# A change to a kernel

A Trainium2 kernel in raw Bass. Each change is traced through the code before it is run; then its result is given, and at the end why.

## The inputs

From the reference program:

~~~python
kernel_name = 'mk_gnn_resnorm_d4_gnn_r32_8e0280'
~~~

The reference program's inputs, by name, type and shape:

~~~text
x: float32 [3125, 256]
src: int32 [53125]
dst: int32 [53125]
edge_attr_128: float32 [53125, 128]
edge_type_16: int32 [53125]
L0_gnn_W1: float32 [256, 128]
L0_gnn_a1: float32 [1, 256]
L0_gnn_W2: float32 [256, 128]
L0_gnn_a2: float32 [1, 256]
L1_gnn_relvectors: float32 [16, 256]
L1_gnn_w_ih: float32 [768, 256]
L1_gnn_w_hh: float32 [768, 256]
L1_gnn_b_ih: float32 [768]
L1_gnn_b_hh: float32 [768]
L2_gnn_W: float32 [256, 256]
L2_gnn_b: float32 [256]
L2_gnn_mag_w: float32 [1, 256]
L2_gnn_mag_b: float32 [1]
L2_gnn_attn_w: float32 [1, 512]
L3_gnn_Wq1: float32 [256, 256]
L3_gnn_bq1: float32 [256]
L3_gnn_Wk1: float32 [256, 256]
L3_gnn_bk1: float32 [256]
L3_gnn_Wv1: float32 [256, 256]
L3_gnn_bv1: float32 [256]
L3_gnn_We1: float32 [128, 256]
L3_gnn_be1: float32 [256]
L3_gnn_Ws1: float32 [256, 256]
L3_gnn_bs1: float32 [256]
L3_gnn_Wq2: float32 [256, 256]
L3_gnn_bq2: float32 [256]
L3_gnn_Wk2: float32 [256, 256]
L3_gnn_bk2: float32 [256]
L3_gnn_Wv2: float32 [256, 256]
L3_gnn_bv2: float32 [256]
L3_gnn_We2: float32 [128, 256]
L3_gnn_be2: float32 [256]
L3_gnn_Ws2: float32 [256, 256]
L3_gnn_bs2: float32 [256]
~~~

## The kernel

This version passes the check below. Parts that the changes do not touch are left out, as marked.

~~~python
from contextlib import ExitStack
import concourse.bass as bass
from concourse import mybir
F32 = mybir.dt.float32
I32 = mybir.dt.int32
BF16 = mybir.dt.bfloat16
ALU = mybir.AluOpType
ACT = mybir.ActivationFunctionType
AX = mybir.AxisListType.X
P = 128
N, F = 3125, 256
E = 53125
NT = -(-N // P)
# ... lines 14 to 22 left out
ET = 440
# ... lines 24 to 26 left out
EU = -(-E // P)
TU = EU // J
HB = 8
NH = ET // HB
NHU = EU // HB
NB = 16
NBT = EA // NB
CELLS = NB + 2
ACW = 272
LHW = 260
KVW = 256 + LHW
# ... lines 38 to 43 stand in the diff
NREL = 16
def last_of_batch(r):
    return r % PB == PB - 1 or r == PAIRS - 1
def window_no(r):
    return r // PB * (PB + 1) + r % PB
def pairs_behind(t):
    return t // 2 if t % 2 == 0 and t // 2 % PB else t // 2 + 1
# ... lines 51 to 57 left out
def graph_layers(nc, a, out):
    ctx = ExitStack()
    with ctx:
        def sb(name, shape, dt=F32):
            return ctx.enter_context(nc.sbuf_tensor(name, shape, dt))
        def held(scope, name, shape, dt=F32):
            return scope.enter_context(nc.sbuf_tensor(name, shape, dt))
# ... lines 65 to 85 left out
        place_tab = dram("place_tab", [NH, P, HB * P], BF16)
        t_tab = dram("t_tab", [2, EA], I32)
        bu_tab = dram("bu_tab", [EU], I32)
# ... lines 89 to 110 left out
        turn_i = sb("turn_i", [1, PAIRS], I32)
        not_first = sb("not_first", [P, NBT])
        small = sb("small", [P, 3, 16, GRP])
        we = sb("we", [ED, F])
# ... lines 115 to 127 stand in the diff
        def credit(eng, signal, n):
            eng.sem_inc(signal, n)
        def group(t, i):
# ... lines 131 to 133 left out
        def bc_last(ap, n):
            return ap.unsqueeze(2).broadcast_to([P, GRP, n])
        def tile_ints(row, t0, n, eng, top):
            return nc.values_load_multi_w_load_instructions(row[0:1, t0:t0 + n], engines=[eng], min_val=0, max_val=top,
                                                            skip_runtime_bounds_check_because="made from the sorted destinations")[1]
        def turns(r0, n):
            return nc.values_load_multi_w_load_instructions(turn_i[0:1, r0:r0 + n], engines=[mybir.EngineType.PE], min_val=0, max_val=1,
                                                            skip_runtime_bounds_check_because="a comparison's result")[1]
        def last_ints(n, top):
            return nc.values_load_multi_w_load_instructions(last_i[0:1, n:n + 1], engines=[mybir.EngineType.SP], min_val=0, max_val=top,
# ... lines 144 to 148 left out
        iota_r = held(first_layers, "iota_r", [P, NREL])
# ... lines 150 to 159 left out
        relr = held(early, "relr", [NREL, F])
        tables1 = ctx.enter_context(ExitStack())
        srcU = held(tables1, "srcU", [P, EU], I32)
        dlocU = held(tables1, "dlocU", [P, EU])
        typU = held(tables1, "typU", [P, EU])
        in_first = held(tables1, "in_first", [P, EU])
        in_next = held(tables1, "in_next", [P, EU])
        blockU_i = held(tables1, "blockU_i", [1, EU], I32)
# ... lines 168 to 179 left out
        def start_up():
# ... lines 181 to 186 left out
            with ExitStack() as scope:
# ... lines 188 to 219 left out
                with nc.Block() as block:
                    @block.sync
                    def _(sp):
# ... lines 223 to 236 left out
                        sp.dma_start(U[:, :], pk_tab[0:EU * P].rearrange("(p e) -> p e", e=J * P)).then_inc(u_in, 16)
# ... lines 238 to 248 left out
                        sp.dma_start(blockU_i[0:1, :], bu_tab[:].unsqueeze(0)).then_inc(u_back, 16)
# ... lines 250 to 255 left out
                    def _(pool):
                        nc.gpsimd.iota(iota_n[:, :], pattern=[[1, P]], base=0, channel_multiplier=0, allow_small_or_imprecise_dtypes=True)
                        nc.gpsimd.iota(iota_p[:, :], pattern=[[1, 1]], base=0, channel_multiplier=1, allow_small_or_imprecise_dtypes=True)
                        nc.gpsimd.iota(iota_r[:, :], pattern=[[1, NREL]], base=0, channel_multiplier=0, allow_small_or_imprecise_dtypes=True)
# ... lines 260 to 266 left out
                        for n in range(2):
                            for lr in range(2):
                                nc.gpsimd.tensor_tensor(wprod[:, 2 * n + lr, :, :], w0[:, :, n * P:(n + 1) * P], bc_a[:, 2 * n + lr, :].unsqueeze(1).broadcast_to([P, 2, P]),
# ... lines 270 to 277 left out
                    def _(dve):
# ... lines 279 to 286 left out
                        step(nc.vector.tensor_tensor(pick[:, :, :], few.unsqueeze(1).broadcast_to([P, NT - 1, NT - 1]),
                                                     few.unsqueeze(2).broadcast_to([P, NT - 1, NT - 1]), ALU.is_equal))
# ... lines 289 to 320 left out
                        step(nc.vector.tensor_tensor(less_t[:, :, :], bc[:, 0:NT].unsqueeze(1).broadcast_to([TP, J, NT]),
                                                     tv[:, :].unsqueeze(2).broadcast_to([TP, J, NT]), ALU.is_le))
                        step(nc.vector.tensor_reduce(per_t[:, 0, :], less_t[:, :, :], AX, ALU.add))
                        step(nc.vector.tensor_tensor(less_t[:, :, :], less_t[:, :, :], bc[:, NT:2 * NT].unsqueeze(1).broadcast_to([TP, J, NT]), ALU.mult))
# ... lines 325 to 339 left out
                        step(nc.vector.scalar_tensor_tensor(by_tile, per_t[:, 0, :].unsqueeze(2).broadcast_to([TP, J, P]), -float(P), by_tile, ALU.mult, ALU.add))
# ... lines 341 to 404 left out
                    def _(act):
                        act.dma_start(w0[:, :, 0:P], a["L0_gnn_W1"].rearrange("(k p) f -> p k f", p=P)).then_inc(ld_w, 16)
                        act.dma_start(w0[:, :, P:F], a["L0_gnn_W2"].rearrange("(k p) f -> p k f", p=P)).then_inc(ld_w, 16)
                        for n, name in enumerate(("L0_gnn_a1", "L0_gnn_a2")):
                            act.dma_start(bc_a[:, 2 * n:2 * n + 2, :].rearrange("p a c -> p (a c)"), a[name].broadcast_to([P, F])).then_inc(ld_w, 16)
# ... lines 410 to 459 left out
        RA = 32
        WIN = 5
        def columns_in(bank):
            numbers = PS[bank][:, 0:P + NREL]
            nc.vector.tensor_copy(numbers[:, 0:P], iota_n[:, :])
            return numbers, nc.vector.tensor_copy(numbers[:, P:P + NREL], iota_r[:, :])
        def aggregate0():
            names = "lo_in0 lo_in1 lo_in2 lo_in3 oht_ready oh_ready z_terms z_ready w_ready rows_ready products added dve act".split()
            lo_in0, lo_in1, lo_in2, lo_in3, oht_ready, oh_ready, z_terms, z_ready, w_ready, rows_ready, products, added, dv, ac = [
# ... lines 469 to 476 left out
            c0 = Hf[0:1, 2 * per:2 * per + 2 * EA].rearrange("o (n t) -> o n t", n=2)
            ends = Hf[0:1, 2 * per + 2 * EA:2 * per + 3 * EA].bitcast(BF16).rearrange("o (n t) -> o n t", n=2)
            ccol, all_c = (Hf[:, 2 * per + 3 * EA + n * NBT:2 * per + 3 * EA + (n + 1) * NBT] for n in range(2))
# ... lines 480 to 486 stand in the diff
                with nc.Block() as block:
                    @block.gpsimd
                    def _(pool):
                        for t in range(ET):
                            if t >= RA:
                                pool.wait_ge(products, pairs_behind(t - RA))
                            nc.gpsimd.indirect_dma_start(out=grow[:, t % RA, :], out_offset=None, in_=h_tab,
                                                         in_offset=bass.IndirectOffsetOnAxis(ap=srcT[:, t:t + 1], axis=0)).then_inc(g_ready[t % RA], 16)
                    @block.sync
                    def _(sp):
# ... lines 497 to 520 left out
                        for g in range(NH + 4):
# ... lines 522 to 524 left out
                            if g < NH:
                                sp.dma_start(lo_b[:, g % 4, :], lo_tab[g * HB * P:(g + 1) * HB * P].unsqueeze(0).broadcast_to([P, HB * P])).then_inc(lo_in[g % 4], 16)
                            if g >= 8 and g % 6 == 2:
                                segments((g - 8) // 6)
                        for u in range(3):
                            sp.wait_ge(oht_out[u], (NH + 2 - u) // 3 * 16)
                    @block.vector
                    def _(dve):
                        step = Chain(dve, dv)
                        def one_hots_of_places(g):
                            dve.wait_ge(lo_in[g % 4], (g // 4 + 1) * 16)
                            if g >= 3:
                                dve.wait_ge(z_terms, g - 2)
# ... lines 538 to 546 stand in the diff
                            dve.wait_ge(z_terms, g + 1)
                            if g >= 2:
                                dve.wait_ge(w_ready, g - 1)
                            step(nc.vector.tensor_reduce(z[:, g % 2, :, :], PS[6 + g % 2][:, 0:HB * 6].rearrange("p (u a c) -> p u c a", u=HB, c=2), AX, ALU.add))
                            for t in range(g * HB, (g + 1) * HB):
                                dve.wait_ge(g_ready[t % RA], gathered(t, RA))
                            step(nc.vector.tensor_tensor(z[:, g % 2, :, :], z[:, g % 2, :, :], grow[:, s0:s0 + HB, F:F + 2], ALU.add))
                            nc.vector.scalar_tensor_tensor(z[:, g % 2, :, :], z[:, g % 2, :, :], 0.2, z[:, g % 2, :, :], ALU.mult, ALU.max).then_inc(z_ready, 1)
                        def add_to(block_of, bank, number):
                            if number > 0:
                                dve.wait_ge(added, number)
                            window = acc[:, ds(block_of, 1), 0:F + 2].rearrange("p a c -> p (a c)")
# ... lines 559 to 567 stand in the diff
                            nc.vector.tensor_tensor(nextB[0:R, some, 1:P], dB[0:R, some, 1:P], dB[0:R, some, 0:P - 1], ALU.is_equal)
                            nc.vector.tensor_tensor(nextB[R:2 * R, some, 1:P][:, :, ::-1], dB[R:2 * R, some, 1:P], dB[R:2 * R, some, 0:P - 1], ALU.is_equal)
                        def penalties(b):
# ... lines 571 to 601 left out
                        numbers, copied = columns_in(5)
                        step(copied)
                        for g in range(3):
                            one_hots_of_places(g)
# ... lines 606 to 622 stand in the diff
                                penalties(2 * (g - 23))
# ... lines 624 to 629 stand in the diff
                            s0 = g * HB % RA
                            act.wait_ge(z_ready, g + 1)
                            nc.scalar.activation(grow[:, s0:s0 + HB, F:F + 2], z[:, g % 2, :, :], ACT.Exp, scale=-1.0).then_inc(w_ready, 1)
                            act.wait_ge(w_ready, g + 1)
                            for u in range(HB):
                                for h in range(2):
                                    part = grow[:, s0 + u, h * P:(h + 1) * P]
                                    last = nc.scalar.activation(part, part, ACT.Copy, scale=grow[:, s0 + u, F + h:F + h + 1])
                                last.then_inc(rows_ready, 1)
                    @block.tensor
                    def _(pe):
                        def terms(g):
                            blocks = tile_ints(block_i, g * HB, HB, mybir.EngineType.PE, NT - 1)
# ... lines 643 to 645 left out
                            for u in range(HB):
                                mm = nc.tensor.matmul(PS[6 + g % 2][:, u * 6:(u + 1) * 6], ohT[:, g % 3, u * P:(u + 1) * P],
                                                      s_bf[:, ds(blocks[u], 1), :, :].rearrange("p b a c -> p (b a c)"), start=True, stop=True)
                            mm.then_inc(z_terms, 1)
                        def first(r):
                            t, n = 2 * r, window_no(r)
# ... lines 652 to 669 stand in the diff
                            if r % 4 == 0:
                                turn = turns(r, 4)
                            if r % PB == 0:
                                first(r)
                            if not last_of_batch(r):
                                first(r + 1)
                            second(r, turn[r % 4])
                            if r % 4 == 1 and r // 4 + 2 < NH:
                                terms(r // 4 + 2)
            gathers_done(ET, RA)
        def finish0():
# ... lines 681 to 683 left out
            with ExitStack() as scope:
# ... lines 685 to 691 left out
                with nc.Block() as block:
# ... lines 693 to 698 left out
                    def _(dve):
                        step = Chain(dve, dv)
                        def shares(i):
# ... lines 702 to 706 left out
                            step(nc.vector.tensor_tensor(r.rearrange("p n (h c) -> p n h c", h=2), group(acc, i)[:, :, 0:F].rearrange("p n (h c) -> p n h c", h=2),
                                                         rden.unsqueeze(3).broadcast_to([P, GRP, 2, P]), ALU.mult))
# ... lines 709 to 719 left out
                        for i in range(NG + 2):
# ... lines 721 to 726 left out
                            if i == 1:
# ... lines 728 to 730 left out
                                by_tile = PS[6][:, 0:EU].rearrange("q (j p) -> q j p", j=J)
# ... lines 732 to 734 left out
                    def _(pe):
# ... lines 736 to 740 left out
                        for j in range(J):
                            mm = nc.tensor.matmul(PS[6][:, j * TU:(j + 1) * TU], off_u[:, j:j + 1].broadcast_to([TU, P]), ident[0:TU, 0:TU], start=True, stop=True)
# ... lines 743 to 761 left out
                    def _(act):
# ... lines 763 to 770 left out
                        for i in range(NG + 1):
# ... lines 772 to 778 left out
                            if i == 1:
                                for n, table in enumerate((dlocU, srcU, typU)):
                                    act.wait_ge(u_ready, n + 1)
                                    nc.scalar.copy(table[:, :].rearrange("q (p j) -> q j p", j=J), PS[n + 1][:, 0:EU].rearrange("q (j p) -> q j p", j=J))
# ... lines 783 to 785 left out
                    def _(sp):
# ... lines 787 to 790 left out
                        for n in range(2):
                            sp.dma_start(bc_a2[:, n, :], a["L2_gnn_attn_w"][:, n * F:(n + 1) * F].broadcast_to([P, F])).then_inc(ld_x, 16)
                        sp.dma_start(bc_b2[:, 0:F], a["L2_gnn_b"].unsqueeze(0).broadcast_to([P, F])).then_inc(ld_x, 16)
                        sp.dma_start(bc_b2[:, F:F + 1], a["L2_gnn_mag_b"].unsqueeze(0).broadcast_to([P, 1])).then_inc(ld_x, 16)
# ... lines 795 to 797 left out
                        sp.dma_start(bc_t[:, :], a["L1_gnn_b_ih"].unsqueeze(0).broadcast_to([P, 768])).then_inc(ld_x, 16)
                        sp.dma_start(bc_b[:, :], a["L1_gnn_b_hh"].unsqueeze(0).broadcast_to([P, 768])).then_inc(ld_x, 16)
# ... lines 800 to 810 left out
        def aggregate1():
            a_in = [sem(f"a1_a_in{u}") for u in range(3)]
            aT_out = [sem(f"a1_aT_out{u}") for u in range(3)]
            names = "oh_ready products added at_ready at_taken fix_in fix_out dve".split()
# ... lines 815 to 825 stand in the diff
                aT = room_flat[:, 2 * F + 3 * HB * ED:2 * F + 3 * HB * (ED + P)].rearrange("p (u e) -> p u e", u=3)
                afix = held(scope, "afix", [P, ED])
                xT = held(scope, "xTh", [P, 2, 2, P])
# ... lines 829 to 831 left out
                with nc.Block() as block:
                    @block.gpsimd
                    def _(pool):
                        for t in range(EU):
                            if t >= RA:
                                pool.wait_ge(products, t - RA + 1)
                            nc.gpsimd.indirect_dma_start(out=grow[:, t % RA, 0:F], out_offset=None, in_=x_tab,
                                                         in_offset=bass.IndirectOffsetOnAxis(ap=srcU[:, t:t + 1], axis=0)).then_inc(g_ready[t % RA], 16)
                    @block.sync
                    def _(sp):
                        def load(g):
                            starts = tile_ints(start_i, g * HB, HB, mybir.EngineType.SP, E - P)
# ... lines 844 to 848 left out
                        for g in range(NH + 1):
                            if g + 1 < NH:
# ... lines 851 to 860 left out
                        sp.wait_ge(at_taken, 2 * NH + 1)
                        for u in range(3):
                            sp.wait_ge(aT_out[u], (NH + 2 - u) // 3 * 16)
# ... lines 864 to 868 left out
                    def _(dve):
                        def one_hots(g):
                            s0 = g * HB % RA
                            if g >= 2:
                                dve.wait_ge(products, (g - 1) * HB)
                            nc.vector.tensor_tensor(oh[:, g % 2, :, :], numbers[:, 0:P].unsqueeze(1).broadcast_to([P, HB, P]),
# ... lines 875 to 890 stand in the diff
                            step(nc.vector.tensor_tensor(wprod[:, 0, :], bc_b2[:, 0:F], bc_a2[:, n, :], ALU.mult))
                            step(nc.vector.tensor_reduce(bc_b2[:, F + 1 + n:F + 2 + n], wprod[:, 0, :], AX, ALU.add))
                        def take_hidden(n):
                            dve.wait_ge(gh_ready, n + 1)
                            if n >= 2:
                                dve.wait_ge(gh_out[n % 2], n // 2 * 16)
                            nc.vector.tensor_tensor(gh[:, n % 2, 0:512], PS[4][:, :], bc_t[:, 0:512], ALU.add)
# ... lines 898 to 904 stand in the diff
                            if g + 1 < NHU:
# ... lines 906 to 914 stand in the diff
                            act.wait_ge(at_ready, 2 * g + half + 1)
                            if g >= 3:
                                act.wait_ge(aT_out[g % 3], g // 3 * 16)
# ... lines 918 to 924 left out
                        act.wait_ge(at_ready, 2 * NH + 1)
                        act.wait_ge(aT_out[0], (NH + 2) // 3 * 16)
                        nc.scalar.copy(aT[:, 0, 0:P], PS[6][:, 0:P]).then_inc(at_taken, 1)
                    @block.tensor
                    def _(pe):
# ... lines 930 to 952 left out
                        for g in range(NHU):
                            pe.wait_ge(oh_ready, g + 1)
                            for u in range(HB):
                                t = g * HB + u
# ... lines 957 to 963 stand in the diff
                                    if u == 1:
                                        hidden_transposes(g // 2)
                                    elif u == 6:
                                        hidden_products(g // 2)
                                if g == NHU - 1 and u == 3:
                                    pe.wait_ge(fix_in, 16)
                                    pe.wait_ge(at_taken, 2 * NH)
                                    nc.tensor.transpose(PS[6][:, 0:P], afix[:, :], ident[:, :]).then_inc(at_ready, 1)
            gathers_done(EU, RA)
        def finish1():
# ... lines 974 to 982 left out
            with ExitStack() as scope:
                xT = held(scope, "xT1", [P, 2, 2, P])
                xT2 = held(scope, "xT2", [P, 2, 2, P])
                cT = H[0:NREL, :, 0:P]
# ... lines 987 to 998 left out
                with nc.Block() as block:
# ... lines 1000 to 1025 left out
                    def _(pe):
                        def counts(m):
                            if m >= 2:
                                pe.wait_ge(c_taken, m - 1)
                            for t in range(m * CB, min(NT, (m + 1) * CB)):
                                mm = nc.tensor.transpose(PS[6 + m % 2][0:NREL, t % CB * P:(t % CB + 1) * P], acc[:, t, F:F + NREL], ident[:, :])
# ... lines 1032 to 1040 left out
                        def products(t):
# ... lines 1042 to 1050 left out
                        def turn(s):
# ... lines 1052 to 1070 left out
                        for k in range(STEPS1):
                            if k + 1 < NT:
                                transposes(k + 1)
                            if k < NT:
                                products(k)
                            if k > NT + GRP and k - LAG2 < NT:
                                turn(k - LAG2)
                            if 0 <= k - LAG2 - 1 < NT:
                                project(k - LAG2 - 1)
                            if 0 <= k - LAG2 and k <= NT + GRP:
                                turn(k - LAG2)
                    @block.scalar
                    def _(act):
                        step = Chain(act, ac)
                        def take_counts(m):
                            act.wait_ge(c_ready, m + 1)
                            n = min(CB, NT - m * CB)
                            nc.scalar.copy(cT[:, m * CB:m * CB + n, :], PS[6 + m % 2][0:NREL, 0:n * P].rearrange("p (t c) -> p t c", t=n)).then_inc(c_taken, 1)
# ... lines 1089 to 1240 left out
        STEPS = PAIRS + LAG + 2
# ... lines 1242 to 1244 left out
        def softmax_at(p):
            b, k = (p // 8 - 1, p % 8) if p < PAIRS else (NBT - 1, p - PAIRS)
            return (b, k) if b >= 0 and k < 3 else None
        class RunningSoftmax:
# ... lines 1249 to 1299 left out
            def dve(self, dve, step, b, part):
# ... lines 1301 to 1304 left out
                elif part == 1:
# ... lines 1306 to 1309 left out
                    first = self.cells(self.back)[:, 0:heads, 0]
# ... lines 1311 to 1316 left out
                    step(nc.vector.tensor_tensor(self.fac[:, :], before, first, ALU.subtract))
# ... lines 1318 to 1338 left out
        def aggregate2():
            names = "oht_in0 oht_in1 oht_in2 oh_ready terms_ready sums_done rows_ready products added zeroed dve".split()
            oht_in0, oht_in1, oht_in2, oh_ready, terms_ready, sums_done, rows_ready, products, added, zeroed, dv = [
                sem("a2_" + n) for n in names]
            oht_in = (oht_in0, oht_in1, oht_in2)
            with ExitStack() as scope:
                grow = held(scope, "grow2", [P, R2, F + 2])
                oh = held(scope, "oh2", [P, 2, HB, P])
# ... lines 1347 to 1351 left out
                with nc.Block() as block:
                    @block.gpsimd
                    def _(pool):
                        for t in range(ET):
                            if t >= R2:
                                pool.wait_ge(products, t - R2 + 1)
# ... lines 1358 to 1366 left out
                    def _(dve):
                        step = Chain(dve, dv)
                        def one_hots(g):
                            if g >= 2:
                                dve.wait_ge(products, (g - 1) * HB)
                            nc.vector.tensor_tensor(oh[:, g % 2, :, :], numbers[:, 0:P].unsqueeze(1).broadcast_to([P, HB, P]),
                                                    dlocT[:, g * HB:(g + 1) * HB].unsqueeze(2).broadcast_to([P, HB, P]), ALU.is_equal).then_inc(oh_ready, 1)
                        def scores(g):
# ... lines 1375 to 1380 left out
                            nc.vector.tensor_tensor(al, al, grow[:, s0:s0 + HB, F + 1], ALU.add).then_inc(sums_done, 1)
                        def rescale(c, block_of_first):
                            dve.wait_ge(sm.fm_taken, c + 1)
                            if c > 0:
                                dve.wait_ge(added, c * NB)
                            part = acc[:, ds(block_of_first, 1), 0:F + 1].rearrange("p a c -> p (a c)")
                            nc.vector.tensor_tensor(part, part, sm.fm[:, :].broadcast_to([P, F + 1]), ALU.mult).then_inc(sm.rescaled, 1)
                            dve.wait_ge(sm.rescaled, c + 1)
                        def add_window(t, block_of):
                            dve.wait_ge(products, t + 1)
                            if t > 0:
                                dve.wait_ge(added, t)
                            window = acc[:, ds(block_of, 1), 0:F + 1].rearrange("p a c -> p (a c)")
                            nc.vector.tensor_tensor(window, window, PS[2 + t % WIN2][:, 0:F + 1], ALU.add).then_inc(added, 1)
                        sm.begin().then_inc(zeroed, 1)
                        dve.wait_ge(zeroed, 1)
                        numbers, copied = columns_in(6)
                        step(copied)
                        one_hots(0)
                        for b in range(SLOTS):
                            c = b - 2
                            for j in range(8):
                                if j % 4 == 0 and 2 * j < weighed(c):
                                    blocks = tile_ints(block_i, c * NB + 2 * j, HB, mybir.EngineType.DVE, NT - 1)
# ... lines 1405 to 1438 left out
                    def _(pe):
                        def terms(g):
                            blocks = tile_ints(block_i, g * HB, HB, mybir.EngineType.PE, NT - 1)
# ... lines 1442 to 1448 left out
                        for b in range(SLOTS):
                            c = b - 2
                            for j in range(8):
# ... lines 1452 to 1456 left out
                                for t in range(c * NB + 2 * j, c * NB + 2 * j + 2):
                                    if 2 * j < weighed(c):
# ... lines 1459 to 1461 left out
                                        if t >= WIN2:
                                            pe.wait_ge(added, t - WIN2 + 1)
                                        nc.tensor.matmul(PS[2 + t % WIN2][:, 0:F + 1], oh[:, t // HB % 2, t % HB, :], grow[:, t % R2, 0:F + 1],
                                                         start=True, stop=True).then_inc(products, 1)
            gathers_done(ET, R2)
        class Projection:
# ... lines 1468 to 1482 left out
            def load(self, sp):
                for n, letter in enumerate("qkvs"):
                    sp.dma_start(self.wq[:, :, n * F:(n + 1) * F], a[f"L3_gnn_W{letter}{self.layer}"].rearrange("(k p) f -> p k f", p=P)).then_inc(self.ld_w, 16)
                    sp.dma_start(self.b_all[:, n * F:(n + 1) * F], a[f"L3_gnn_b{letter}{self.layer}"].unsqueeze(0).broadcast_to([P, F])).then_inc(self.ld_w, 16)
                sp.dma_start(self.b_e[:, :], a[f"L3_gnn_be{self.layer}"].unsqueeze(0).broadcast_to([P, F])).then_inc(self.ld_w, 16)
# ... lines 1488 to 1501 left out
            def turn(self, pe, t):
# ... lines 1503 to 1507 left out
            def products(self, pe, t):
# ... lines 1509 to 1569 left out
        def finish2():
# ... lines 1571 to 1573 left out
            with ExitStack() as scope:
# ... lines 1575 to 1579 left out
                with nc.Block() as block:
# ... lines 1581 to 1683 left out
                    def _(pe):
                        def turn(t):
# ... lines 1686 to 1705 left out
        UB = 40
# ... lines 1707 to 1709 left out
        OHS = 10
# ... lines 1711 to 1720 left out
        def attend(layer):
            tag = f"t{layer}"
            names = "oht_in0 oht_in1 oht_in2 at_in0 at_in1 at_in2 oh_ready e_ready filled q_ready q_used sums_done msg_ready act_ready products added zeroed k_added v_added dve act".split()
            (oht_in0, oht_in1, oht_in2, at_in0, at_in1, at_in2, oh_ready, e_ready, filled, q_ready, q_used, sums_done, msg_ready, act_ready,
             products, added, zeroed, k_added, v_added, dv, ac) = [sem(f"{tag}_{n}") for n in names]
            oht_in, at_in = (oht_in0, oht_in1, oht_in2), (at_in0, at_in1, at_in2)
            edge_pairs, place = edge_order()
            with ExitStack() as scope:
# ... lines 1729 to 1732 left out
                oh = held(scope, f"{tag}_oh", [P, OHS, P])
                ohT = held(scope, f"{tag}_ohT", [P, 3, HB * P], BF16)
                sm = RunningSoftmax(scope, f"{tag}s", H3, None)
                with nc.Block() as block:
                    @block.gpsimd
                    def _(pool):
                        for t in range(ET):
                            p, u = t // 2, t % UB
                            row = bass.IndirectOffsetOnAxis(ap=srcT[:, t:t + 1], axis=0)
                            if plain(p):
                                if t % 2 == 0 and t >= UB:
                                    pool.wait_ge(products, (t - UB) // 2 + 1)
# ... lines 1745 to 1759 left out
                    def _(dve):
# ... lines 1761 to 1785 left out
                        def weigh_first_heads(g):
# ... lines 1787 to 1791 left out
                            nc.vector.tensor_tensor(part, part, weights.broadcast_to([P, HB, heads, C3]), ALU.mult).then_inc(msg_ready, 1)
# ... lines 1793 to 1796 left out
                        def rescale(c, block_of_first):
                            dve.wait_ge(sm.fm_taken, c + 1)
                            if c > 0:
                                dve.wait_ge(added, c * (PB + 1))
                            part = acc[:, ds(block_of_first, 1), 0:LHW].rearrange("p a (h c) -> p (a h) c", h=H3)
                            nc.vector.tensor_tensor(part, part, sm.fm[:, :].unsqueeze(2).broadcast_to([P, H3, C3 + 1]), ALU.mult).then_inc(sm.rescaled, 1)
                        def add_to(block_of, bank, number):
                            if number > 0:
                                dve.wait_ge(added, number)
                            window = acc[:, ds(block_of, 1), 0:LHW].rearrange("p a c -> p (a c)")
                            nc.vector.tensor_tensor(window, window, bank, ALU.add).then_inc(added, 1)
                        def add_window(r, blocks):
                            dve.wait_ge(products, r + 1)
                            if r % PB == 0:
                                dve.wait_ge(sm.rescaled, r // PB + 1)
                            add_to(blocks[2 * r % HB], window_of(4, r, LHW), window_no(r))
                        def add_own_window(r, blocks):
                            dve.wait_ge(products, r + 1)
# ... lines 1815 to 1818 left out
                        blocks = following = None
                        for p in range(STEPS):
# ... lines 1821 to 1827 left out
                            if q >= 2 and q % 4 == 2:
                                blocks = following
# ... lines 1830 to 1848 left out
                    def _(act):
                        def fill(p):
# ... lines 1851 to 1853 left out
                            if 2 * p >= UB:
                                act.wait_ge(products, p + 1 - UB // 2)
# ... lines 1856 to 1858 left out
                        def one_hots(q):
                            if 2 * q >= OHS:
                                act.wait_ge(products, q + 1 - OHS // 2)
                            pair = oh[:, 2 * q % OHS:2 * q % OHS + 2, :]
                            for v in range(2):
                                last = nc.scalar.activation(pair[:, v, :], iota_n[:, :], ACT.Abs, bias=dlocT[:, 2 * q + v:2 * q + v + 1], scale=-1.0)
                            step(last)
                            nc.scalar.activation(pair, pair, ACT.Relu, bias=ones[:, 0:1], scale=-1.0).then_inc(oh_ready, 1)
# ... lines 1867 to 1877 left out
                        for p in range(STEPS):
# ... lines 1879 to 1885 left out
                            if 0 <= q < PAIRS:
                                if q % 8 == 0:
                                    act.wait_ge(sm.w_ready, q // 8 + 1)
                                    act.wait_ge(v_added, plains(min(PAIRS, q + 8)))
# ... lines 1890 to 1897 left out
                    def _(pe):
# ... lines 1899 to 1924 left out
                        blocks = tile_ints(block_i, 0, HB, mybir.EngineType.PE, NT - 1)
# ... lines 1926 to 1929 left out
                        def first(r):
# ... lines 1931 to 1936 left out
                            if n >= WINS:
                                pe.wait_ge(added, n - WINS + 1)
                            nc.tensor.matmul(window_of(4, r, LHW), oh[:, t % OHS, :], kv[:, t % UB, F:KVW], start=True, stop=True, skip_group_check=True)
                        def second(r, turn):
# ... lines 1941 to 1943 left out
                            ones_of, rows_of = oh[:, t % OHS, :], kv[:, t % UB, F:KVW]
                            if last_of_batch(r):
                                pe.wait_ge(added, n - WINS + 1)
                                nc.tensor.matmul(own_window_of(4, r, LHW), ones_of, rows_of, start=True, stop=True, skip_group_check=True).then_inc(products, 1)
                            else:
                                nc.tensor.matmul(window_by_turn(4, r, turn, LHW), ones_of, rows_of, start=False, stop=True, skip_group_check=True).then_inc(products, 1)
                        for p in range(STEPS):
# ... lines 1951 to 1959 left out
                            if p + 1 < PAIRS:
                                if (p + 1) % 4 == 0:
                                    blocks = tile_ints(block_i, 2 * (p + 1), HB, mybir.EngineType.PE, NT - 1)
# ... lines 1963 to 1965 left out
                            if 0 <= q < PAIRS:
                                first(q)
                                if q % PB:
                                    if q % 4 == 1:
                                        turn = turns(q - 1, 4)
# ... lines 1971 to 1982 left out
        def between():
# ... lines 1984 to 1986 left out
            with ExitStack() as scope:
# ... lines 1988 to 1993 left out
                with nc.Block() as block:
# ... lines 1995 to 2050 left out
                    def _(pe):
                        def turn(t):
# ... lines 2053 to 2061 left out
        def last_rows():
            ld = [sem(f"l_ld{i}") for i in range(NG)]
            var_ready, std_ready, f_ready, y_ready, y_out, dv = [sem("l_" + n) for n in "var_ready std_ready f_ready y_ready y_out dve".split()]
            with ExitStack() as scope:
# ... lines 2066 to 2068 left out
                with nc.Block() as block:
                    @block.sync
                    def _(sp):
                        for i in range(NG):
                            sp.dma_start(group(skip, i), table_rows(skip2_tab, i)).then_inc(ld[i], 16)
                        for i in range(NG - 1):
                            sp.wait_ge(y_ready, (i + 1) * GRP)
                            rows_of = slice(i * GRP * P, (i + 1) * GRP * P)
                            sp.dma_start(out[rows_of, :].rearrange("(t p) f -> p t f", p=P), group(H, i)).then_inc(y_out, 16)
# ... lines 2078 to 2135 left out
~~~

## The check

Each version is built for the chip and then run in the instruction-level simulator with its race detector on. The run must end, and the outputs must be finite and agree with the reference within bounds. A version can fail by a data race, a semaphore race, a deadlock, NaN or inf, wrong values, a read of memory that it has not written, or a refusal by the build. The simulator fills memory that was never written with NaN and refuses most reads of bytes that still belong to an earlier tile.

## Change 1, to the kernel above

~~~diff
--- before.py
+++ after.py
@@ -38,6 +38,7 @@
 PAIRS = ET // 2
 PB = NB // 2
 WINS = 3
+WINS0 = 5
 BIG = 1.0e30
 H3, C3 = 4, 64
 ED = 128
@@ -115,13 +116,13 @@
         BANKS = ctx.enter_context(nc.psum_tensor("bank", [P, 8, 512], F32))
         PS = [BANKS[:, i, :] for i in range(8)]
         accf = acc[:, :, :].rearrange("p a b -> p (a b)")
-        def window_of(first, r, width):
-            return BANKS[:, first + r % PB % WINS, 0:width]
-        def own_window_of(first, r, width):
-            return BANKS[:, first + (r % PB + 1) % WINS, 0:width]
-        def window_by_turn(first, r, turn, width):
-            here, there = r % PB % WINS, (r % PB + 1) % WINS
-            two = BANKS[:, first + here:first + there + 1, :] if here < there else BANKS[:, first:first + WINS, :][:, ::-2, :]
+        def window_of(first, r, width, wins=WINS):
+            return BANKS[:, first + window_no(r) % wins, 0:width]
+        def own_window_of(first, r, width, wins=WINS):
+            return BANKS[:, first + (window_no(r) + 1) % wins, 0:width]
+        def window_by_turn(first, r, turn, width, wins=WINS):
+            here, there = window_no(r) % wins, (window_no(r) + 1) % wins
+            two = BANKS[:, first + here:first + there + 1, :] if here < there else BANKS[:, first:first + wins, :][:, ::1 - wins, :]
             return two[:, ds(turn, 1), 0:width].rearrange("p a c -> p (a c)")
         def ds(start, n):
             return bass.ds(start, n)
@@ -480,7 +481,7 @@
             flat = lambda t: t.rearrange("p b e -> p (b e)")
             with ExitStack() as scope:
                 grow = held(scope, "grow0", [P, RA, F + 2])
-                oh = held(scope, "oh0", [P, 2, HB, P])
+                oh = held(scope, "oh0", [P, 3, HB, P])
                 spare = Hf[:, 5120:5120 + 7 * HB * P // 2].bitcast(BF16).rearrange("p (u e) -> p u e", u=7)
                 lo_b, ohT = spare[:, 0:4, :], spare[:, 4:7, :]
                 z = held(scope, "z0", [P, 2, HB, 2])
@@ -538,9 +539,9 @@
                                 dve.wait_ge(oht_out[g % 3], g // 3 * 16)
                             nc.vector.tensor_scalar(ohT[:, g % 3, :], lo_b[:, g % 4, :], iota_p[:, 0:1], None, ALU.is_equal).then_inc(oht_ready, 1)
                         def one_hots(g):
-                            if g >= 2:
-                                dve.wait_ge(products, (g - 1) * HB // 2)
-                            nc.vector.tensor_tensor(oh[:, g % 2, :, :], numbers[:, 0:P].unsqueeze(1).broadcast_to([P, HB, P]),
+                            if g >= 3:
+                                dve.wait_ge(products, (g - 2) * HB // 2)
+                            nc.vector.tensor_tensor(oh[:, g % 3, :, :], numbers[:, 0:P].unsqueeze(1).broadcast_to([P, HB, P]),
                                                     dlocT[:, g * HB:(g + 1) * HB].unsqueeze(2).broadcast_to([P, HB, P]), ALU.is_equal).then_inc(oh_ready, 1)
                         def logits(g):
                             s0 = g * HB % RA
@@ -559,9 +560,9 @@
                             nc.vector.tensor_tensor(window, window, bank, ALU.add).then_inc(added, 1)
                         def add_window(r, blocks):
                             dve.wait_ge(products, r + 1)
-                            add_to(blocks[2 * r % HB], window_of(0, r, F + 2), window_no(r))
+                            add_to(blocks[2 * r % HB], window_of(0, r, F + 2, WINS0), window_no(r))
                             if last_of_batch(r):
-                                add_to(blocks[2 * r % HB + 1], own_window_of(0, r, F + 2), window_no(r) + 1)
+                                add_to(blocks[2 * r % HB + 1], own_window_of(0, r, F + 2, WINS0), window_no(r) + 1)
                         def same_node(b):
                             dve.wait_ge(d_in, 16 * 2 * H3)
                             some = slice(b, b + 4)
@@ -606,17 +607,17 @@
                         one_hots(0)
                         logits(0)
                         for g in range(NH):
+                            if g + 1 < NH:
+                                logits(g + 1)
+                                one_hots(g + 1)
+                            if g > 0:
+                                add_window(4 * g - 1, blocks)
                             blocks = tile_ints(block_i, g * HB, HB, mybir.EngineType.DVE, NT - 1)
                             add_window(4 * g, blocks)
-                            if g + 1 < NH:
-                                one_hots(g + 1)
-                            add_window(4 * g + 1, blocks)
-                            if g + 1 < NH:
-                                logits(g + 1)
                             if g + 3 < NH:
                                 one_hots_of_places(g + 3)
+                            add_window(4 * g + 1, blocks)
                             add_window(4 * g + 2, blocks)
-                            add_window(4 * g + 3, blocks)
                             if 13 <= g < 20:
                                 same_node(4 * (g - 13))
                             if 23 <= g < 37:
@@ -624,6 +625,7 @@
                             at = {10: 0, 22: 1, 40: 2}.get(g)
                             if at is not None:
                                 segments(at)
+                        add_window(PAIRS - 1, blocks)
                     @block.scalar
                     def _(act):
                         for g in range(NH):
@@ -652,18 +654,19 @@
                             if t % HB == 0:
                                 pe.wait_ge(oh_ready, t // HB + 1)
                             pe.wait_ge(rows_ready, t + 1)
-                            if n >= WINS:
-                                pe.wait_ge(added, n - WINS + 1)
-                            nc.tensor.matmul(window_of(0, r, F + 2), oh[:, t // HB % 2, t % HB, :], grow[:, t % RA, :], start=True, stop=True, skip_group_check=True)
+                            if n >= WINS0:
+                                pe.wait_ge(added, n - WINS0 + 1)
+                            nc.tensor.matmul(window_of(0, r, F + 2, WINS0), oh[:, t // HB % 3, t % HB, :], grow[:, t % RA, :], start=True, stop=True, skip_group_check=True)
                         def second(r, turn):
                             t, n = 2 * r + 1, window_no(r) + 1
                             pe.wait_ge(rows_ready, t + 1)
-                            rows_of, ones_of = grow[:, t % RA, :], oh[:, t // HB % 2, t % HB, :]
+                            rows_of, ones_of = grow[:, t % RA, :], oh[:, t // HB % 3, t % HB, :]
                             if last_of_batch(r):
-                                pe.wait_ge(added, n - WINS + 1)
-                                nc.tensor.matmul(own_window_of(0, r, F + 2), ones_of, rows_of, start=True, stop=True, skip_group_check=True).then_inc(products, 1)
+                                if n >= WINS0:
+                                    pe.wait_ge(added, n - WINS0 + 1)
+                                nc.tensor.matmul(own_window_of(0, r, F + 2, WINS0), ones_of, rows_of, start=True, stop=True, skip_group_check=True).then_inc(products, 1)
                             else:
-                                nc.tensor.matmul(window_by_turn(0, r, turn, F + 2), ones_of, rows_of, start=False, stop=True, skip_group_check=True).then_inc(products, 1)
+                                nc.tensor.matmul(window_by_turn(0, r, turn, F + 2, WINS0), ones_of, rows_of, start=False, stop=True, skip_group_check=True).then_inc(products, 1)
                         terms(0)
                         terms(1)
                         for r in range(PAIRS):
@@ -815,11 +818,13 @@
             oh_ready, products, added, at_ready, at_taken, fix_in, fix_out, dv = [sem("a1_" + n) for n in names]
             xt_ready, xt_taken, gh_ready, gh_taken = [sem("a1_" + n) for n in "xt_ready xt_taken gh_ready gh_taken".split()]
             gh_out = [sem(f"a1_gh_out{u}") for u in range(2)]
-            WIN1 = 3
+            WIN1, LAG1 = 4, 2
             HALVES = 2 * NH
             def halves_before(t):
                 return min(HALVES, 2 + t * (HALVES - 2) // (EU - HB))
             AC = F + NREL
+            def sums_of(t):
+                return PS[t % WIN1][:, P + NREL:P + NREL + AC]
             with ExitStack() as scope:
                 grow = held(scope, "grow1", [P, RA, AC])
                 oh = held(scope, "oh1", [P, 2, HB, P])
@@ -875,16 +880,15 @@
                                                     dlocU[:, g * HB:(g + 1) * HB].unsqueeze(2).broadcast_to([P, HB, P]), ALU.is_equal)
                             nc.vector.tensor_tensor(grow[:, s0:s0 + HB, F:AC], numbers[:, P:P + NREL].unsqueeze(1).broadcast_to([P, HB, NREL]),
                                                     typU[:, g * HB:(g + 1) * HB].unsqueeze(2).broadcast_to([P, HB, NREL]), ALU.is_equal).then_inc(oh_ready, 1)
-                        def add_windows(g):
-                            blocks = tile_ints(blockU_i, g * HB, HB, mybir.EngineType.DVE, NT - 2)
-                            for u in range(HB):
-                                t = g * HB + u
+                        def add_windows(t0, t1, blocks):
+                            for t in range(t0, t1):
+                                u = t % HB
                                 dve.wait_ge(products, t + 1)
                                 if t > 0:
                                     dve.wait_ge(added, 2 * t)
                                 for n, of_block in enumerate((in_first, in_next)):
                                     window = acc[:, n:NT - 1 + n, :][:, ds(blocks[u], 1), 0:AC].rearrange("p a c -> p (a c)")
-                                    nc.vector.scalar_tensor_tensor(window, PS[t % WIN1][:, 0:AC], of_block[:, t:t + 1], window, ALU.mult, ALU.add).then_inc(added, 1)
+                                    nc.vector.scalar_tensor_tensor(window, sums_of(t), of_block[:, t:t + 1], window, ALU.mult, ALU.add).then_inc(added, 1)
                         def score_weights(n):
                             step(nc.vector.tensor_tensor(wprod[:, :, :], w2T[:, :, 0:F], bc_a2[:, n, :].unsqueeze(1).broadcast_to([P, 2, F]), ALU.mult))
                             step(nc.vector.tensor_reduce(w2T[:, :, F + 1 + n:F + 2 + n].rearrange("p k a -> p (k a)"), wprod[:, :, :], AX, ALU.add))
@@ -898,7 +902,7 @@
                             nc.vector.tensor_tensor(gh[:, n % 2, 512:768], PS[5][:, 0:F], bc_b[:, 512:768], ALU.add).then_inc(gh_taken, 1)
                         step = Chain(dve, dv)
                         step(nc.vector.tensor_tensor(bc_t[:, 0:512], bc_t[:, 0:512], bc_b[:, 0:512], ALU.add))
-                        numbers, copied = columns_in(WIN1)
+                        numbers, copied = columns_in(WIN1 - 1)
                         step(copied)
                         one_hots(0)
                         for g in range(NHU):
@@ -906,9 +910,13 @@
                                 one_hots(g + 1)
                             if g % 2 == 1 and g // 2 < NT:
                                 take_hidden(g // 2)
-                            add_windows(g)
+                            if g > 0:
+                                add_windows(g * HB - LAG1, g * HB, blocks)
+                            blocks = tile_ints(blockU_i, g * HB, HB, mybir.EngineType.DVE, NT - 2)
+                            add_windows(g * HB, (g + 1) * HB - LAG1, blocks)
                             if g in (10, 12):
                                 score_weights(g // 2 - 5)
+                        add_windows(EU - LAG1, EU, blocks)
                     @block.scalar
                     def _(act):
                         def take_transposed(g, half):
@@ -957,7 +965,7 @@
                                 pe.wait_ge(g_ready[t % RA], gathered(t, RA))
                                 if t >= WIN1:
                                     pe.wait_ge(added, 2 * (t - WIN1 + 1))
-                                nc.tensor.matmul(PS[t % WIN1][:, 0:AC], oh[:, g % 2, u, :], grow[:, t % RA, :], start=True, stop=True).then_inc(products, 1)
+                                nc.tensor.matmul(sums_of(t), oh[:, g % 2, u, :], grow[:, t % RA, :], start=True, stop=True).then_inc(products, 1)
                                 for k in range(halves_before(t), halves_before(t + 1)):
                                     transposes(k // 2, k % 2)
                                 if g % 2 == 0 and g // 2 < NT:
~~~

### Trace

**Step 1, the hunks in order.**
- `WINS0 = 5` is new.
- The three window helpers take `wins` and index by `window_no(r)`. `attend` shares them.
- aggregate0 `oh` grows from 2 to 3 slots, 4 KiB more per partition. `one_hots` uses `g % 3` and waits on `products` one group later.
- `add_window` and the PE's `first` and `second` use banks 0 to 4, with waits on `added`.
- The DVE loop is reordered: `add_window(4g-1)` moves into the next trip, and a last `add_window(PAIRS - 1)` follows the loop.
- aggregate1: `WIN1, LAG1 = 4, 2`. `sums_of(t)` is bank `t % 4`, columns 144 to 415. `columns_in(WIN1 - 1)` still names bank 3. The adds lag by two tiles.

**Step 2, window helpers.** Does `attend` change? `window_no(r) = r//8*9 + r%8`, and 9 is a multiple of 3, so modulo 3 it equals the old index. `::1 - wins` is `::-2` there, as before. For five banks, here=4 and there=0 give `[::-4]`, which picks banks 4 and 0: turn 0 is here, turn 1 is there. Otherwise two adjacent banks are taken. The addressing is right.

**Step 3, five banks in aggregate0.** `first(r)` for window n waits `added >= n-4`, so window n-5 has been drained. r=0 to 4 give n=0 to 4 without a wait. r=7 is last of batch: own window n=8, bank 3, waits for 4, so window 3 is drained. r=8 gives n=9, bank 4, and waits for 5. r=219 has `window_no` 27*9+3=246, own window 247, wait 243. `add_to` increments once per window in the same numbering. `start=False` lands in a bank that `first(r)` or `first(r+1)` opened by `start=True`, since `first(r + 1)` precedes `second(r)`. Numbers sit in bank 5 and terms in 6 and 7, so no printed aggregate0 access shares banks 0 to 4. Unprinted penalty and segment lines are not judged.

**Step 4, `oh` slots.** `one_hots(3)` writes slot 0, last used by pairs 0 to 3, and waits `products >= (3-2)*4 = 4`. `one_hots(54)` waits for 208, covering group 51, pairs 204 to 207. The PE reads `t // HB % 3`. The slots are consistent.

**Step 5, can the reordered DVE loop hang?** Trip g starts with adds issued through pair 4g-2. `logits(g+1)` waits `z_terms >= g+2`, which needs `terms(g+1)`, issued after `second(4g-3)`. That needs `first(4g-2)`, whose drain wait lies far behind the adds already issued. It also waits `w_ready >= g`, which is group g-1's exp, fed by a `z_ready` already given. Its gathers need about 4g-8 products. `one_hots(g+1)` needs `products >= 4g-4`, already met. `add_window(4g-1)` needs `second(4g-1)`, which may follow `first(4g)`; that needs `oh_ready >= g+1` and group g's rows, given one trip earlier. The places for g+3 wait on `z_terms >= g+1`, already passed. No cycle appears.

**Step 6, `blocks` registers.** `add_window(4g-1, blocks)` comes before the new `tile_ints`, and 2r % 8 = 6 uses entries 6 and 7 of the old group. Trip 0 skips it. The tail covers pair 219 with group 54's values. In aggregate1 the lagged adds use u=6 and 7 of the old group, and `EU - LAG1` to EU ends at tile 415. No tile is missed or doubled.

**Step 7, shapes in aggregate1.** 144+272=416 columns, inside the 512 of one bank. The add has one tensor input in PSUM and one in SBUF, which is legal. The numbers occupy columns 0 to 143 of bank 3, disjoint bytes. A `start=True` matmul clears the bank's bits but leaves unwritten bytes intact (the Trainium skill's page "PSUM — Partial Sum Buffer"), so the numbers survive.

**Step 8, bank 3 shared by two engines, middle trip.** Tiles with t % 4 == 3 now write bank 3, while the DVE's `one_hots` reads `numbers` there. Same bank and same quadrants collide even at disjoint columns, as the same PSUM page says. Take g=10. `one_hots(11)` waits `products >= 80`, so matmul 79 (bank 3) has finished. The next bank 3 matmul is t=83, which waits `added >= 2*(83-4+1) = 160`. The 160th increment is the second add of tile 79, issued on the DVE after `one_hots(11)` because of the lag. The VectorE queue is strict FIFO and the increment fires when that later add finishes, with its own `wait_ge(added, 2 * t)` before it. Matmul 83 therefore follows the read. The steady state is ordered. Last trip: g=50 issues `one_hots(51)` after products 400; t=403 waits for 800, the adds of tile 399, after it.

**Step 9, bank 3 in the first trip.** `one_hots(0)` increments `oh_ready` to 1. Trip g=0 then issues `one_hots(1)`. Its guard `if g >= 2` is false, so it waits on nothing. On the PE, `pe.wait_ge(oh_ready, g + 1)` asks for 1 during tiles 0 to 7. Tile 3 waits for its gather; `if t >= WIN1` is 3 >= 4, false, so there is no wait on `added`. Its matmul writes `PS[3][:, 144:416]`. `one_hots(1)` reads `PS[3][:, 0:128]` and `[:, 128:144]` on all partitions. Does something else order them? `oh_ready` 2 is asked for only at tile 8. `added` is first asked for at t=4, after the matmul in question. `gh_taken` comes from `take_hidden(0)` in trip 1, too late to order tile 3 without stopping the kernel. Lines 930 to 952 hold the transposes and hidden helpers; they are left out and not guessed at, but no printed increment made between `one_hots(1)` and the first add could be waited on except `oh_ready` 2. In the old version banks 0 to 2 held the sums and bank 3 the numbers alone, so this pair did not exist.

**Step 10, aggregate1 liveness.** `one_hots(g+1)` needs products 8g. Matmul 8g-1 needs `added >= 2*(8g-4)`, while the DVE has given 2*(8g-2). `take_hidden` in odd g needs work issued after matmul 8g-2, which needs 2*(8g-5). No hang.

**Step 11, weighing.** The aggregate0 rework, the register order and the steady state of aggregate1 hold. What remains is tile 3's matmul against `one_hots(1)` in bank 3: different engines, same bank and quadrants, no wait between them. The bytes are disjoint, so values would survive if the two do not meet in time; whether it is reported depends on the check treating a bank as shared. Space for the extra 4 KiB cannot be totalled from the printed lines. The forecast is a PSUM bank conflict reported as a data race in aggregate1's first group.

Verdict before the run: it fails with a data race (chance of passing: 36 in 100).

### Result

The version failed with a data race.

~~~text
PsumBankConflict: PSUM bank conflict (core 0): PE WRITE(bank) and the earlier DVE READ(bank) both use PSUM bank 3, partitions 0-31, and nothing orders them: the earlier instruction is DVE instruction #871 and engine PE is only synchronized with DVE instructions through #869.
Prior Instruction I-20820 : DVE TensorTensor out=[dt.float32@grow1_set+2432:[[8704, 128], [272, 8], [1, 16]]] in=[dt.float32@bank_set+1664:[[4096, 128], [0, 8], [1, 16]], dt.float32@typU_set+8:[[416, 128], [1, 8], [0, 16]]] op=AluOpType.is_equal  update:S[a1_oh_ready]++1
Current Instruction I-29024 :  PE Matmult wait:S[g_ready3]>=240 out=[dt.float32@bank_set+1680:[[4096, 128], [1, 272]]] in=[dt.float32@grow1_set+816:[[8704, 128], [1, 272]], dt.float32@oh1_set+384:[[2048, 128], [1, 128]]] start_tensor_calc=True stop_tensor_calc=True tile_size=(128, 128) tile_position=(0, 0)  update:S[a1_products]++1
~~~

## Trying a fix

Step 9 found this fault. The prior instruction, with `typU` offset 8 and update `a1_oh_ready`, is `one_hots(1)`. The PE matmul at `bank_set+1680` (3*512+144) and `grow1_set+816` (3*272) is tile 3. It needs `oh_ready` 2 before writing bank 3.

~~~diff
--- before.py
+++ after.py
@@ -964,4 +964,6 @@
                                 t = g * HB + u
                                 pe.wait_ge(g_ready[t % RA], gathered(t, RA))
+                                if t == WIN1 - 1:
+                                    pe.wait_ge(oh_ready, 2)
                                 if t >= WIN1:
                                     pe.wait_ge(added, 2 * (t - WIN1 + 1))
~~~

Tile 3 now follows both reads of `one_hots(1)`, which waits on nothing, so no cycle arises. The third `oh_ready` increment needs `products >= 8` and hence follows the new wait. From tile 7 on, the waits on `added`, together with the waits on `products` in `one_hots`, order bank 3. No space or count changes. The remaining risk is a later fault hidden by this stop, for example in left-out lines of aggregate1 or in `attend`, whose helpers changed; that risk looks small. Chance of passing: 90 in 100.

The patched version passed the check.

The run confirms that tile 3 was the access left unordered, and that bank 3 is then ordered to the end without a hang (tile 7 waits for the adds of tile 3, and the lagged adds, together with the waits on `products` in `one_hots`, order bank 3 from tile 11 on); the patched version was not run on a chip. The patch cures the fault and keeps the whole change. It gives up only the freedom of tile 3's matmul, and of the PE work queued behind it, to run before `one_hots(1)` has finished. Reading the numbers from SBUF, or from a bank that no other engine uses meanwhile, would also do.

## Why change 1 failed

The deciding rule is that two engines must not use one bank and quadrant unordered, even at disjoint columns; the Trainium skill's PSUM page states it. Before the change, `WIN1 = 3` kept the sums in banks 0 to 2 and `columns_in(WIN1)` kept the numbers alone in bank 3, so separate banks protected the unordered read of group 1.

On a chip, an overlap in time would raise `PSUM_COLLISION` and can give the DVE wrong numbers, by the same page (not run).

The trace in hindsight. Step 9 decided it, and it holds. The result settles step 11's doubt whether the check treats a bank as shared: it does, at disjoint columns. The patched version keeps the third `oh` slot, the five banks and the reordered loop of aggregate0, so their space and order pass the check, as steps 3 to 6 had argued for the order. It also runs aggregate1 to its end with four banks and the lag of two tiles, which agrees with step 8's steady-state ordering and step 10's liveness. Steps 3 and 9 set aside left-out lines. For step 9 the message settles that none of them orders the pair, since it finds the PE synchronized only with DVE instructions through #869; for step 3 the passing run found no fault in them.

To carry over. When a PSUM ring grows into a bank that another engine reads as a constant, check the first trips, where both sides' guards (`if g >= 2`, `if t >= WIN1`) skip their waits; disjoint columns do not separate the accesses.
